# Moving the x transposes and the feed-forward product to other PSUM banks, with new tensor-engine waits

A Trainium2 kernel in raw Bass, reviewed for correctness before it was run.

## The reference

~~~python
import numpy as np
import jax
import jax.numpy as jnp
def _softmax(x, axis=-1):
    return jax.nn.softmax(x, axis=axis)
def _gelu(x):
    return jax.nn.gelu(x, approximate=True)
def _silu(x):
    return jax.nn.silu(x)
def _sigmoid(x):
    return jax.nn.sigmoid(x)
def _layernorm(x, axis=-1, eps=1e-05):
    m = jnp.mean(x, axis=axis, keepdims=True)
    v = jnp.var(x, axis=axis, keepdims=True)
    return (x - m) / jnp.sqrt(v + eps)
def _scatter_add(tgt, idx, src, axis=0):
    return tgt.at[idx].add(src)
def _segment_sum(src, seg, n):
    return jax.ops.segment_sum(src, seg, n)
kernel_name = 'mk_flamingo_gated_d1_seqx_r4_aa0103'
def setup_inputs(seed: int=0):
    np.random.seed(seed)
    _w = jnp.asarray
    def _rec_inputs():
        import jax
        import jax.numpy as jnp
        _rk = jax.random.key(seed)
        x = 0.0003765 + 1 * jax.random.normal(jax.random.fold_in(_rk, 1), (128, 128, 256), jnp.float32)
        _lenS = 128 - jax.random.randint(jax.random.fold_in(_rk, 7), (128,), 0, max(1, 128 // 4) + 1, jnp.int32)
        _lenS2 = 128 - jax.random.randint(jax.random.fold_in(_rk, 8), (128,), 0, max(1, 128 // 4) + 1, jnp.int32)
        _ctx_1024P = jax.random.normal(jax.random.fold_in(_rk, 11), (128, 16, 256), jnp.float32)
        _ctx_1024c = jax.random.dirichlet(jax.random.fold_in(_rk, 511), 0.3 * jnp.ones((16,), jnp.float32), (128, 128))
        _ctx_1024t = jnp.einsum('bsk,bkd->bsd', _ctx_1024c, _ctx_1024P)
        _ctx_1024t = _ctx_1024t * jax.lax.rsqrt(jnp.mean(jnp.square(_ctx_1024t)) + 1e-12) * 0.953939
        ctx_1024 = -0.000292821 + 1.00034 * (_ctx_1024t + 0.3 * jax.random.normal(jax.random.fold_in(_rk, 611), (128, 128, 256), jnp.float32))
        _validS = jnp.arange(128)[None, :] < _lenS[:, None]
        _validS2 = jnp.arange(128)[None, :] < _lenS2[:, None]
        _causal = jnp.tril(jnp.ones((128, 128), dtype=bool))
        mask_1x1xSxS2_ik0 = jnp.where(jnp.broadcast_to(_validS2[0:1, None, None, :], (1, 1, 128, 128)), 0, 1).astype(jnp.int32)
        _g = jax.random.normal(jax.random.fold_in(_rk, 9001), (2, 1), jnp.float32)
        _g = jnp.sign(_g) * jnp.maximum(jnp.abs(_g), 1.0) + (_g == 0) * 1.0
        g_xattn = _g[0]
        g_ffn = _g[1]
        return (x, ctx_1024, mask_1x1xSxS2_ik0, g_xattn, g_ffn)
    x, ctx_1024, mask_1x1xSxS2_ik0, g_xattn, g_ffn = _rec_inputs()
    def _L0_xattn_setup():
        import jax, jax.numpy as jnp
        import numpy as np
        HEADS = 16
        key = jax.random.key(seed)
        ks = jax.random.split(key, 8)
        N, S, E = (2, 512, 256)
        scale = 1.0 / np.sqrt(E)
        inp = {'values': jax.random.normal(ks[0], (N, S, E), jnp.float32), 'keys': jax.random.normal(ks[1], (N, S, E), jnp.float32), 'query': jax.random.normal(ks[2], (N, S, E), jnp.float32), 'mask': jnp.tril(jnp.ones((1, 1, S, S), jnp.int32)), 'Wv': jax.random.normal(ks[3], (E, E), jnp.float32) * scale, 'bv': jnp.zeros((E,), jnp.float32), 'Wk': jax.random.normal(ks[4], (E, E), jnp.float32) * scale, 'bk': jnp.zeros((E,), jnp.float32), 'Wq': jax.random.normal(ks[5], (E, E), jnp.float32) * scale, 'bq': jnp.zeros((E,), jnp.float32), 'Wo': jax.random.normal(ks[6], (E, E), jnp.float32) * scale, 'bo': jnp.zeros((E,), jnp.float32)}
        return inp
    _L0_xattn_all = _L0_xattn_setup()
    _L0_xattn_in = {k: v for k, v in _L0_xattn_all.items() if k in ('Wv', 'bv', 'Wk', 'bk', 'Wq', 'bq', 'Wo', 'bo')}
    del _L0_xattn_all
    def _L0_ffn_setup():
        import jax, jax.numpy as jnp
        import numpy as np
        D_MODEL = 256
        key = jax.random.key(seed)
        k_x, k_w, k_a1, k_a2 = jax.random.split(key, 4)
        x = jax.random.normal(k_x, (4, 512, D_MODEL), dtype=jnp.float32)
        weight = jax.random.normal(k_w, (D_MODEL, D_MODEL), dtype=jnp.float32) * 0.02
        aux_weight1 = jax.random.normal(k_a1, (D_MODEL, D_MODEL), dtype=jnp.float32) * 0.02
        aux_weight2 = jax.random.normal(k_a2, (D_MODEL, D_MODEL), dtype=jnp.float32) * 0.02
        bias = jnp.zeros((D_MODEL,), dtype=jnp.float32)
        return {'x': x, 'weight': weight, 'aux_weight1': aux_weight1, 'aux_weight2': aux_weight2, 'bias': bias}
    _L0_ffn_all = _L0_ffn_setup()
    _L0_ffn_in = {k: v for k, v in _L0_ffn_all.items() if k in ('weight', 'aux_weight1', 'aux_weight2', 'bias')}
    del _L0_ffn_all
    return {'x': x, 'ctx_1024': ctx_1024, 'mask_1x1xSxS2_ik0': mask_1x1xSxS2_ik0, 'g_xattn': g_xattn, 'g_ffn': g_ffn, 'L0_xattn_Wv': _L0_xattn_in['Wv'], 'L0_xattn_bv': _L0_xattn_in['bv'], 'L0_xattn_Wk': _L0_xattn_in['Wk'], 'L0_xattn_bk': _L0_xattn_in['bk'], 'L0_xattn_Wq': _L0_xattn_in['Wq'], 'L0_xattn_bq': _L0_xattn_in['bq'], 'L0_xattn_Wo': _L0_xattn_in['Wo'], 'L0_xattn_bo': _L0_xattn_in['bo'], 'L0_ffn_weight': _L0_ffn_in['weight'], 'L0_ffn_aux_weight1': _L0_ffn_in['aux_weight1'], 'L0_ffn_aux_weight2': _L0_ffn_in['aux_weight2'], 'L0_ffn_bias': _L0_ffn_in['bias']}
def reference(x, ctx_1024, mask_1x1xSxS2_ik0, g_xattn, g_ffn, L0_xattn_Wv, L0_xattn_bv, L0_xattn_Wk, L0_xattn_bk, L0_xattn_Wq, L0_xattn_bq, L0_xattn_Wo, L0_xattn_bo, L0_ffn_weight, L0_ffn_aux_weight1, L0_ffn_aux_weight2, L0_ffn_bias):
    import jax
    import jax.numpy as jnp
    def _L0_xattn_ref(values, keys, query, mask, Wv, bv, Wk, bk, Wq, bq, Wo, bo):
        import jax, jax.numpy as jnp
        import numpy as np
        HEADS = 16
        N, Lq, E = query.shape
        H = HEADS
        D = E // H
        v = (values @ Wv + bv).reshape(N, -1, H, D)
        k = (keys @ Wk + bk).reshape(N, -1, H, D)
        q = (query @ Wq + bq).reshape(N, Lq, H, D)
        energy = jnp.einsum('nqhd,nkhd->nhqk', q, k)
        neg = jnp.finfo(energy.dtype).min
        energy = jnp.where(mask == 0, neg, energy)
        attn = jax.nn.softmax(energy / jnp.sqrt(jnp.asarray(D, energy.dtype)), axis=-1)
        out = jnp.einsum('nhqk,nkhd->nqhd', attn, v).reshape(N, Lq, E)
        return out @ Wo + bo
    def _L0_ffn_ref(x, weight, aux_weight1, aux_weight2, bias):
        import jax, jax.numpy as jnp
        import numpy as np
        D_MODEL = 256
        h = jnp.einsum('btc,cd->btd', x, weight)
        h = jnp.einsum('btc,cd->btd', h, aux_weight1)
        h = jnp.einsum('btc,cd->btd', h, aux_weight2)
        return jnp.tanh(h + bias)
    x = x + jnp.tanh(g_xattn[0]) * _L0_xattn_ref(ctx_1024, ctx_1024, _layernorm(x, axis=-1), mask_1x1xSxS2_ik0, L0_xattn_Wv, L0_xattn_bv, L0_xattn_Wk, L0_xattn_bk, L0_xattn_Wq, L0_xattn_bq, L0_xattn_Wo, L0_xattn_bo)
    x = x + jnp.tanh(g_ffn[0]) * _L0_ffn_ref(_layernorm(x, axis=-1), L0_ffn_weight, L0_ffn_aux_weight1, L0_ffn_aux_weight2, L0_ffn_bias)
    return x
_drawn_inputs = setup_inputs
def setup_inputs(seed=0):
    import zlib
    import numpy as np
    out = dict(_drawn_inputs(seed))
    spreads = {'L0_xattn_bv': (0.0, 0.1),
     'L0_xattn_bk': (0.0, 0.1),
     'L0_xattn_bq': (0.0, 0.1),
     'L0_xattn_bo': (0.0, 0.1),
     'L0_ffn_bias': (0.0, 0.1)}
    factors = {}
    for name, (base, spread) in spreads.items():
        noise = np.random.default_rng([zlib.crc32(name.encode()), seed]).standard_normal(out[name].shape)
        drawn = base * np.exp(spread * noise) if base else spread * noise
        out[name] = jnp.asarray(drawn.astype(out[name].dtype))
    for name, factor in factors.items():
        out[name] = (out[name] * factor).astype(out[name].dtype)
    return out
~~~

## The kernel before

This version passed the check below.

Parts that the change does not touch are left out, as marked.

~~~python
from contextlib import ExitStack
import concourse.bass as bass
from concourse import mybir
F32 = mybir.dt.float32
F32R = mybir.dt.float32r
BF16 = mybir.dt.bfloat16
I32 = mybir.dt.int32
ACT = mybir.ActivationFunctionType
ALU = mybir.AluOpType
AX = mybir.AxisListType
P = 128
E = 256
KT = E // P
H = 16
D = E // H
G = 4
ROWS = 2 * D
SLOTS = H // G
PAIR = 2
TOK = PAIR * P
X_RING = 8
Y_RING = 4
V_RING = 3
EPS = 1e-5
FAR = 2.0 ** 100
def gated_xattn_block(nc, x, ctx, mask, g_xattn, g_ffn, Wv, bv, Wk, bk, Wq, bq, Wo, bo,
                      W1, W2, W3, b_ffn, out):
    NP = x.shape[0] // PAIR
    NB = NP * PAIR
    END = NP - 6
    x_v = x.rearrange("(p b) s e -> s p b e", b=PAIR)
    ctx_v = ctx.rearrange("(p b) s e -> s p b e", b=PAIR)
    out_v = out.rearrange("(p b) s e -> s p b e", b=PAIR)
    with ExitStack() as stack:
        def sb(name, shape, dt=F32):
            return stack.enter_context(nc.sbuf_tensor(name, shape, dt))
        def psum(name, shape):
            return stack.enter_context(nc.psum_tensor(name, shape, F32))
        def sem(name):
            return stack.enter_context(nc.semaphore(name))
        ident = sb("ident", [P, P])
        mask_i, mask_4 = sb("mask_i", [P, P], I32), sb("mask_4", [P, G, P], I32)
        far, far_T = sb("far", [P, P]), sb("far_T", [P, P])
        far_4, ident_4 = sb("far_4", [P, G, P], BF16), sb("ident_4", [P, ROWS], BF16)
        ident_sum = sb("ident_sum", [P, ROWS])
        wq_raw, wk_raw, wv_raw, wo_raw = (sb(n, [P, KT, E]) for n in ("wq_raw", "wk_raw", "wv_raw", "wo_raw"))
        w1_s, w2_s, w3_s = (sb(n, [P, KT, E]) for n in ("w1_s", "w2_s", "w3_s"))
        wq_s, wk_s, wv_s, wo_s, wf_s = (sb(n, [P, 2, KT, E], F32R) for n in ("wq_s", "wk_s", "wv_s", "wo_s", "wf_s"))
        bq_c, bk_c, bv_c = (sb(n, [P, KT]) for n in ("bq_c", "bk_c", "bv_c"))
        parity, one_row = sb("parity", [P, 2]), sb("one_row", [P, KT, 2])
        q_scale = sb("q_scale", [P, 2])
        q_bias, k_bias = sb("q_bias", [P, KT, 2]), sb("k_bias", [P, KT, 2])
        bv_wide = sb("bv_wide", [P, KT, P])
        bo_raw, bo_wide, bf_wide = sb("bo_raw", [1, E]), sb("bo_wide", [P, E]), sb("bf_wide", [P, E])
        ones_row = sb("ones_row", [1, P])
        c_eps, c_minus_half = sb("c_eps", [P, 2 * PAIR]), sb("c_minus_half", [P, 2 * PAIR])
        gates, tgates = sb("gates", [P, 2]), sb("tgates", [P, 2])
        x_in = [sb(f"x_in{i}", [P, PAIR, E]) for i in range(X_RING)]
        ctx_in = [sb(f"ctx_in{i}", [P, PAIR, E]) for i in range(2)]
        ctx_T = sb("ctx_T", [P, KT, TOK])
        xn, yn = sb("xn", [P, PAIR, E]), sb("yn", [P, PAIR, E])
        y_blocks, y_T = sb("y_blocks", [P, PAIR, E]), sb("y_T", [P, KT, TOK])
        xT, cT, yT, aT = (sb(n, [P, 2, KT, TOK], F32R) for n in ("xT", "cT", "yT", "aT"))
        q_aug = [sb(f"q_aug{i}", [P, PAIR, SLOTS, P]) for i in range(2)]
        k_aug = [sb(f"k_aug{i}", [P, PAIR, SLOTS, P]) for i in range(2)]
        v_ones = [sb(f"v_ones{i}", [P, PAIR, H, 2 * D]) for i in range(V_RING)]
        neg_max = sb("neg_max", [P, 2 * H])
        max_T = [sb(f"max_T{i}", [P, 2 * H]) for i in range(2)]
        probs = [sb(f"probs{i}", [P, G, SLOTS, P]) for i in range(2)]
        a_den = [sb(f"a_den{i}", [P, 2, KT, PAIR, P]) for i in range(2)]
        a_rows, den_wide, a_norm = (sb(n, [P, KT * TOK]) for n in ("a_rows", "den_wide", "a_norm"))
        den, den_r = sb("den", [P, 32]), sb("den_r", [P, 32])
        y = [sb(f"y{i}", [P, PAIR, E]) for i in range(Y_RING)]
        th = sb("th", [P, PAIR, E])
        stat6 = sb("stat6", [P, 3, PAIR, 6])
        stat2 = [sb(f"stat2{i}", [P, 2, PAIR, 2]) for i in range(2)]
        ln_t = sb("ln_t", [P, 5, 2 * PAIR])
        ln_v = sb("ln_v", [P, 5, PAIR])
        wT_s, w23_s, w123_s, wo_g = y[1], y[2], y[3], yn
        scratch_a = nc.dram_tensor("scratch_a", [2, P, KT * TOK], F32, kind="Internal").ap()
        scratch_r = nc.dram_tensor("scratch_r", [2 * G, KT * TOK], F32, kind="Internal").ap()
        scratch_y = nc.dram_tensor("scratch_y", [PAIR, P, E], F32, kind="Internal").ap()
        scratch_m = nc.dram_tensor("scratch_m", [2, 2 * H, P], F32, kind="Internal").ap()
        ps_s = psum("ps_s", [P, G, SLOTS, P])
        ps_x = psum("ps_x", [P, SLOTS, P])
        ps_m = [psum(f"ps_m{i}", [P, 512]) for i in range(3)]
        Q_EARLY = 5
        BANK = {"cT": 1, "xT": 0, "k": 0, "q": 0, "v": 1, "yT": 2, "o": 2, "f": 2}
        def bank(name, p):
            if p == 0 and name == "xT":
                return ps_m[2]
            if p < Q_EARLY and name == "q":
                return ps_m[1]
            if p == 0 and name == "v":
                return ps_x[:].rearrange("p s q -> p (s q)")
            if p >= NP - 3 and name == "o" or p == NP - 1 and name == "yT":
                return ps_m[1]
            if p >= NP - 5 and name == "yT" or p == NP - 1 and name == "f":
                return ps_m[0]
            return ps_m[BANK[name]]
        x_landed = [sem(f"x_landed{i}") for i in range(X_RING)]
        ctx_landed = [sem(f"ctx_landed{i}") for i in range(2)]
        y_stored = [sem(f"y_stored{i}") for i in range(Y_RING)]
        wk_landed, wq_landed, wv_landed, qk_bias_landed, mask_landed, gates_landed = (sem(n) for n in (
            "wk_landed", "wq_landed", "wv_landed", "qk_bias_landed", "mask_landed", "gates_landed"))
        ffn_landed, out_landed, bf_landed = sem("ffn_landed"), sem("out_landed"), sem("bf_landed")
        sa_landed, a_landed, den_landed, r_landed, wide_landed = (sem(n) for n in (
            "sa_landed", "a_landed", "den_landed", "r_landed", "wide_landed"))
        consts_ready, zeros_ready, ones_ready, spreads_ready, scales_ready, biases_ready = (sem(n) for n in (
            "consts_ready", "zeros_ready", "ones_ready", "spreads_ready", "scales_ready", "biases_ready"))
        w_high, wk_ready, wq_ready, wv_ready, far_ready, far_turned, farT_ready = (sem(n) for n in (
            "w_high", "wk_ready", "wq_ready", "wv_ready", "far_ready", "far_turned", "farT_ready"))
        product_done, product_kept, gates_ready, out_weight, bias_done, bo_ready, out_high, wo_ready, wf_ready, bv_ready = (
            sem(n) for n in ("product_done", "product_kept", "gates_ready", "out_weight", "bias_done", "bo_ready", "out_high",
                             "wo_ready", "wf_ready", "bv_ready"))
        (ctx_turned, cT_high, cT_ready, xT_done, xT_high, xT_ready, yT_done, yT_high, yT_ready, k_done, k_ready, q_done,
         q_ready, v_done, v_ready, o_done, y_ready, f_done, f_kept, f_biased, th_ready, th_gated, res_ready, stat1_ready,
         stat2_ready, recip_ready, a_norm_ready, aT_high, aT_ready, x_biased) = (sem(n) for n in (
             "ctx_turned", "cT_high", "cT_ready", "xT_done", "xT_high", "xT_ready", "yT_done", "yT_high", "yT_ready", "k_done",
             "k_ready", "q_done", "q_ready", "v_done", "v_ready", "o_done", "y_ready", "f_done", "f_kept", "f_biased", "th_ready",
             "th_gated", "res_ready", "stat1_ready", "stat2_ready", "recip_ready", "a_norm_ready", "aT_high", "aT_ready",
             "x_biased"))
        xn_ready, yn_ready = sem("xn_ready"), sem("yn_ready")
        (s_done, max_ready, max_turned, t_done, t_masked, probs_ready, pv_done, a_ready) = (sem(n) for n in (
            "s_done", "max_ready", "max_turned", "t_done", "t_masked", "probs_ready", "pv_done", "a_ready"))
        yn_stored, y_blocks_landed, y_turned = sem("yn_stored"), sem("y_blocks_landed"), sem("y_turned")
        max_stored = [sem(f"max_stored{i}") for i in range(2)]
        max_landed = [sem(f"max_landed{i}") for i in range(2)]
        ln_step, ln_v_step, x_step, y_step = sem("ln_step"), sem("ln_v_step"), sem("x_step"), sem("y_step")
        IDENT = 2
        RSTD = 8
        block = stack.enter_context(nc.Block())
        def wait(eng, semaphore, value):
            if value > 0:
                eng.wait_ge(semaphore, value)
        def is_pair(p):
            return 0 <= p < NP
        def is_batch(i):
            return 0 <= i < NB
        def yn_of(p):
            return ctx_in[0] if p == NP - 1 else yn
        def yT_of(p):
            return xT if p == NP - 1 else yT
        def th_of(p):
            return xn if p == NP - 1 else th
        def flat(a):
            return a.rearrange("p a b -> p (a b)")
        def heads_of(slot):
            return [(j, (slot // 2) * 2 * G + 2 * j + slot % 2) for j in range(G)]
        @block.sync
        def _(sp):
            def load_weight(dst, src, landed):
                sp.dma_start(dst[:], src.rearrange("(k p) n -> p k n", p=P)).then_inc(landed, 16)
            def load_column(dst, src, landed):
                sp.dma_start(dst[:], src.rearrange("(k p) -> p k", p=P), allow_slow_non_contiguous=True).then_inc(landed, 16)
            def load_x(p):
                wait(sp, y_ready, p - X_RING + 1)
                sp.dma_start(x_in[p % X_RING][:], x_v[:, p]).then_inc(x_landed[p % X_RING], 16)
            def load_ctx(p):
                wait(sp, ctx_turned, p - 1)
                if p == 0:
                    sp.dma_start(ctx_in[0][:], ctx_v[:, 0]).then_inc(ctx_landed[0], 16)
                    return
                for a in range(G):
                    rows = slice(a * 32, (a + 1) * 32)
                    sp.dma_start(ctx_in[p % 2][rows].rearrange("c n (b e) -> c (n b) e", e=64),
                                 ctx[PAIR * p:PAIR * (p + 1), :, a * 64:(a + 1) * 64].rearrange("n (b c) e -> c (n b) e", c=32)
                                 ).then_inc(ctx_landed[p % 2], 16)
            def load_first():
                load_x(0)
                load_ctx(0)
                load_weight(wq_raw, Wq, wq_landed)
                load_column(bk_c, bk, qk_bias_landed)
                load_column(bq_c, bq, qk_bias_landed)
                sp.dma_start(wv_raw[:], Wv.rearrange("(p k) n -> p k n", k=KT)).then_inc(wv_landed, 16)
                load_x(1)
                sp.dma_start(mask_i[:], mask[0, 0]).then_inc(mask_landed, 16)
                for r in range(G):
                    sp.dma_start(mask_4[r * ROWS:(r + 1) * ROWS], mask[0, 0].rearrange("(c i) k -> i c k", i=ROWS)).then_inc(mask_landed, 16)
                load_ctx(1)
                load_x(2)
                for j, src in enumerate((g_xattn, g_ffn)):
                    sp.dma_start(gates[:, j:j + 1], src.rearrange("(a n) -> a n", a=1).to_broadcast([P, 1])).then_inc(gates_landed, 16)
            def wo_rows(src, m):
                return src.rearrange("(m j a d) n -> m a j d n", m=KT, a=2, d=D)[m]
            def load_later():
                for dst, src in ((w2_s, W2), (w3_s, W3), (w1_s, W1)):
# ... lines 188 to 246 left out
            for t in range(NP):
# ... lines 248 to 262 left out
                if is_pair(t - 2):
                    write_reciprocals(t - 2)
                    read_a(t - 2)
                if is_pair(t - 4) and t - 4 <= END:
                    write_y(t - 4)
                read_max(2 * t + 1)
# ... lines 269 to 291 left out
        def _(pool):
# ... lines 293 to 327 left out
            def normalise_y(p):
                if p <= END + 1:
                    wait(pool, yn_stored, 16 * p)
                else:
                    pool.wait_ge(yT_done, p - 1 - END)
                pool.wait_ge(y_ready, p + 1)
                normalise(1, yn, y[p % Y_RING], yn_ready)
            def add_out_bias(p):
# ... lines 336 to 342 left out
                nc.gpsimd.tensor_tensor(flat(cT[:, 1]), flat(ctx_T[:]), flat(cT[:, 0]), ALU.subtract).then_inc(cT_ready, 1)
            def divide_a(p):
                pool.wait_ge(a_landed, 16 * (p + 1))
                pool.wait_ge(wide_landed, 16 * (p + 1))
                wait(pool, aT_ready, p)
                nc.gpsimd.tensor_tensor(a_norm[:], a_rows[:], den_wide[:], ALU.mult).then_inc(a_norm_ready, 1)
            def low_of_a(p):
                pool.wait_ge(aT_high, p + 1)
                wait(pool, o_done, p)
                nc.gpsimd.tensor_tensor(flat(aT[:, 1]), a_norm[:], flat(aT[:, 0]), ALU.subtract).then_inc(aT_ready, 1)
            def add_ffn_bias(p):
                if p == 0:
                    pool.wait_ge(bf_landed, 16)
                pool.wait_ge(f_kept, p + 1)
                nc.gpsimd.tensor_tensor(th[:], th[:], bf_wide[:].unsqueeze(1).to_broadcast([P, PAIR, E]), ALU.add).then_inc(f_biased, 1)
            def finish(p):
                pool.wait_ge(th_gated, p + 1)
                tile = flat(y[p % Y_RING][:])
                nc.gpsimd.tensor_tensor(tile, tile, flat(th[:]), ALU.add).then_inc(res_ready, 1)
            nc.gpsimd.memset(neg_max[:], 0.0).then_inc(zeros_ready, 1)
            pool.wait_ge(stat1_ready, 1)
            rstd(0)
            normalise_x(0)
            nc.gpsimd.memset(ones_row[:], 1.0).then_inc(ones_ready, 1)
            nc.gpsimd.memset(v_ones[0][:].rearrange("p a b c -> p (a b c)"), 1.0).then_inc(ones_ready, 1)
            pool.wait_ge(stat1_ready, 2)
            rstd(1)
            normalise_x(1)
            for i in range(1, V_RING):
                nc.gpsimd.memset(v_ones[i][:].rearrange("p a b c -> p (a b c)"), 1.0).then_inc(ones_ready, 1)
            for t in range(NP):
                if t > 0 and is_pair(t + 1):
                    low_of_ctx(t + 1)
                if is_pair(t - 6):
                    add_ffn_bias(t - 6)
                if is_pair(t - 3):
                    divide_a(t - 3)
                if is_pair(t - 6):
                    finish(t - 6)
                if is_pair(t - 2):
                    add_out_bias(t - 2)
                if t == NP - 1:
                    add_out_bias(t - 1)
                    add_out_bias(t)
                if is_pair(t + 2):
                    pool.wait_ge(stat1_ready, t + 3)
                if is_pair(t - 4):
                    pool.wait_ge(stat2_ready, t - 3)
                rstd(t + 2)
                if is_pair(t + 2):
                    normalise_x(t + 2)
                if is_pair(t - 4):
                    normalise_y(t - 4)
                if is_pair(t - 3):
                    low_of_a(t - 3)
            for p in range(NP - 4, NP - 1):
                pool.wait_ge(stat2_ready, p + 1)
                rstd(p + 6)
                normalise_y(p)
            pool.wait_ge(ln_v_step, 1)
            nc.gpsimd.tensor_tensor(ln_v[:, 1, :], ln_v[:, 0, :], c_minus_half[:, 0:PAIR], ALU.pow).then_inc(ln_v_step, 1)
        @block.tensor
        def _(pe):
            PARTS = ((0, 0), (0, 1), (1, 0))
            TERMS = [(k, a, b) for k in range(KT) for a, b in PARTS]
            def transposes(dst, src):
                for k in range(KT):
                    for b in range(PAIR):
                        last = nc.tensor.transpose(dst[:, k * TOK + b * P:k * TOK + (b + 1) * P], src[:, b, k * P:(k + 1) * P], ident[:])
                return last
            def project_T(dst, w, src):
                for m in range(KT):
                    for n, (k, a, b) in enumerate(TERMS):
                        last = nc.tensor.matmul(dst[:, m * TOK:(m + 1) * TOK], w[:, a, k, m * P:(m + 1) * P], src[:, b, k, :],
                                                start=(n == 0), stop=(n == len(TERMS) - 1))
                return last
            def project(dst, src, w):
                for i in range(PAIR):
                    for n, (k, a, b) in enumerate(TERMS):
                        last = nc.tensor.matmul(dst[:, i * E:(i + 1) * E], src[:, a, k, i * P:(i + 1) * P], w[:, b, k, :],
                                                start=(n == 0), stop=(n == len(TERMS) - 1))
                return last
            def turn_first_ctx():
                pe.wait_ge(ctx_landed[0], 16)
                for k in range(KT):
                    for b in range(PAIR):
                        last = nc.tensor.transpose(bank("cT", 0)[:, k * TOK + b * P:k * TOK + (b + 1) * P],
                                                   ctx_in[0][:, b, k::KT], ident[:])
                last.then_inc(ctx_turned, 1)
            def turn_x(p):
                wait(pe, k_ready, p)
                pe.wait_ge(xn_ready, PAIR * (p + 1))
                transposes(bank("xT", p), xn).then_inc(xT_done, 1)
            def turn_y(p):
                pe.wait_ge(k_ready, NP)
                wait(pe, yT_ready, p if p < NP - 1 else 0)
                pe.wait_ge(yn_ready, PAIR * (p + 1))
                for k in range(KT):
                    for b in range(PAIR):
                        last = nc.tensor.transpose(bank("yT", p)[:, k * TOK + b * P:k * TOK + (b + 1) * P],
                                                   yn_of(p)[:, b, k::KT], ident[:])
                last.then_inc(yT_done, 1)
            def make_k(p):
                if p == 0:
                    pe.wait_ge(wk_ready, 1)
                if p > 0:
                    pe.wait_ge(xT_ready, p + 1)
                if p >= Q_EARLY:
                    pe.wait_ge(q_ready, p + 1)
                pe.wait_ge(cT_ready, p + 1)
                project_T(bank("k", p), wk_s, cT).then_inc(k_done, 1)
            def make_q(p):
                if p == 0:
                    pe.wait_ge(wq_ready, 1)
                if p == 1:
                    pe.wait_ge(q_ready, 1)
                if 1 < p < Q_EARLY:
                    pe.wait_ge(v_ready, p)
                pe.wait_ge(xT_ready, p + 1)
                project_T(bank("q", p), wq_s, xT).then_inc(q_done, 1)
            def make_v(p, part):
                if p == 0:
                    pe.wait_ge(wv_ready, 1)
                    pe.wait_ge(cT_ready, 1)
                if 0 < p < Q_EARLY:
                    pe.wait_ge(q_ready, p + 1)
                if p >= Q_EARLY:
                    pe.wait_ge(v_ready, p)
                    pe.wait_ge(cT_ready, p + 1)
                dst = bank("v", p)
                products = [(i, n) for i in range(PAIR) for n in range(len(TERMS))]
                first = 9 if p < Q_EARLY else 7
                for i, n in products[:first] if part == 0 else products[first:]:
                    k, a, b = TERMS[n]
                    last = nc.tensor.matmul(dst[:, i * E:(i + 1) * E], cT[:, a, k, i * P:(i + 1) * P], wv_s[:, b, k, :],
                                            start=(n == 0), stop=(n == len(TERMS) - 1))
                if part == 1:
                    last.then_inc(v_done, 1)
            def make_o(p):
                if p == 0:
                    pe.wait_ge(wo_ready, 1)
                if p < END + 2:
                    wait(pe, f_kept, p - 1)
                elif p == END + 2:
                    pe.wait_ge(f_biased, p - 1)
                else:
                    pe.wait_ge(v_ready, NP)
                    pe.wait_ge(y_ready, p)
                pe.wait_ge(aT_ready, p + 1)
                project(bank("o", p), aT, wo_s).then_inc(o_done, 1)
            def make_f(p):
                if p == 0:
                    pe.wait_ge(wf_ready, 1)
                if p < NP - 4:
                    pe.wait_ge(y_ready, p + 2)
                elif p < NP - 1:
                    pe.wait_ge(f_biased, p)
                pe.wait_ge(yT_ready, p + 1)
                project(bank("f", p), yT_of(p), wf_s).then_inc(f_done, 1)
            def scores(i):
                p, n = i // 2, i % 2
                pe.wait_ge(k_ready, p + 1)
                pe.wait_ge(q_ready, p + 1)
                if i == 1:
                    pe.wait_ge(max_ready, 1)
                wait(pe, t_masked, i - 1)
                for s in range(SLOTS):
                    for j in range(G):
                        rows = slice(j * ROWS, (j + 1) * ROWS)
                        nc.tensor.matmul(ps_s[:, j, s, :], q_aug[p % 2][rows, n, s, :], k_aug[p % 2][rows, n, s, :],
                                         start=(s == 0), stop=False, tile_position=(j * ROWS, 0), skip_group_check=True)
                for r in range(G):
                    rows = slice(r * ROWS, (r + 1) * ROWS)
                    for c in range(G):
                        last = nc.tensor.matmul(ps_s[c * ROWS:(c + 1) * ROWS, r], ident_4[rows, :],
                                                far_4[rows, c, :].unsqueeze(1).to_broadcast([ROWS, SLOTS, P]), start=False, stop=True,
                                                tile_position=(r * ROWS, c * ROWS), skip_group_check=True)
                last.then_inc(s_done, 1)
            def scores_T(i):
                p, n = i // 2, i % 2
                pe.wait_ge(max_landed[i % 2], 32 * (i // 2 + 1))
                if i < NB - 1:
                    pe.wait_ge(max_ready, i + 2)
                else:
                    pe.wait_ge(t_masked, i)
                for s in range(SLOTS):
                    for j in range(G):
                        rows = slice(j * ROWS, (j + 1) * ROWS)
                        last = nc.tensor.matmul(ps_s[:, j, s, :], k_aug[p % 2][rows, n, s, :], q_aug[p % 2][rows, n, s, :],
                                                start=True, stop=True, tile_position=(j * ROWS, 0))
                last.then_inc(t_done, 1)
            def weigh_values(i):
                p, n = i // 2, i % 2
                pe.wait_ge(v_ready, p + 1)
                pe.wait_ge(probs_ready, i + 1)
                wait(pe, a_ready, i)
                for s in range(SLOTS):
                    for j, h in heads_of(s):
                        last = nc.tensor.matmul(ps_x[j * ROWS:(j + 1) * ROWS, s, :], v_ones[p % V_RING][:, n, h, :],
                                                probs[i % 2][:, j, s, :], start=True, stop=True, tile_position=(0, j * ROWS))
                last.then_inc(pv_done, 1)
            def turn_weight(w):
                for k in range(KT):
                    for j in range(KT):
                        last = nc.tensor.transpose(ps_m[2][:, j * E + k * P:j * E + (k + 1) * P], w[:, k, j * P:(j + 1) * P], ident[:])
                last.then_inc(product_done, 1)
            def multiply(w_T, rhs, rows):
                for m in range(KT):
                    for k in range(KT):
                        last = nc.tensor.matmul(ps_m[2][:, m * E:(m + 1) * E], w_T[:, k, rows[m]], rhs[:, k, :],
                                                start=(k == 0), stop=(k == KT - 1))
                last.then_inc(product_done, 1)
            def product(stage):
                if stage == 0:
                    pe.wait_ge(v_ready, 1)
                    pe.wait_ge(ffn_landed, 16 * 3)
                    turn_weight(w2_s)
                if stage == 1:
                    pe.wait_ge(product_kept, 1)
                    multiply(wT_s, w3_s, [slice(m * P, (m + 1) * P) for m in range(KT)])
                if stage == 2:
                    pe.wait_ge(product_kept, 2)
                    turn_weight(w1_s)
                if stage == 3:
                    pe.wait_ge(product_kept, 3)
                    multiply(wT_s, w23_s, [slice(m, E, KT) for m in range(KT)])
                if stage == 4:
                    pe.wait_ge(product_kept, 4)
                    pe.wait_ge(out_landed, 16 * (4 * KT + 1))
                    pe.wait_ge(bv_ready, 1)
                    pe.wait_ge(ones_ready, 1)
                    o = ps_m[2][:, 0:E]
                    nc.tensor.matmul(o, ones_row[:], bo_raw[:], start=True, stop=False)
                    for k in range(KT):
                        last = nc.tensor.matmul(o, bv_wide[:, k, :], wo_raw[:, k, :], start=False, stop=(k == KT - 1))
                    last.then_inc(bias_done, 1)
            pe.wait_ge(consts_ready, IDENT)
            turn_first_ctx()
            make_k(0)
            turn_x(0)
            make_v(0, 0)
            make_v(0, 1)
            make_q(0)
            pe.wait_ge(v_ready, 1)
# ... lines 587 to 589 left out
            for t in range(NP):
                for half in range(2):
# ... lines 592 to 596 left out
                    if half == 0:
                        if is_pair(t - 4):
                            make_o(t - 4)
                        if t + 1 < Q_EARLY:
                            make_q(t + 1)
                    else:
                        if t == NP - 1:
                            weigh_values(i - 2)
                        if t + 1 < Q_EARLY:
                            make_v(t + 1, 0)
                        elif is_pair(t + 1):
                            make_k(t + 1)
                    if is_batch(i - 1):
                        scores_T(i - 1)
                    if half == 0:
                        if t + 1 < Q_EARLY:
                            make_k(t + 1)
                        elif is_pair(t + 1):
                            make_q(t + 1)
                            make_v(t + 1, 0)
                    else:
                        if is_pair(t + 1):
                            make_v(t + 1, 1)
# ... lines 620 to 643 left out
        def _(act):
# ... lines 645 to 647 left out
            def high_of_ctx(p):
                wait(act, k_done, p)
                wait(act, v_done, p)
                high(cT, flat(ctx_T[:]) if p > 0 else bank("cT", 0)[:], ctx_turned, p + 1, cT_high)
            def high_of_x(p):
                wait(act, q_done, p)
                high(xT, bank("xT", p)[:], xT_done, p + 1, xT_high)
            def high_of_y(p):
                wait(act, f_done, p if p < NP - 1 else 0)
                if p <= END:
                    high(yT, flat(y_T[:]), y_turned, p + 1, yT_high)
                else:
                    high(yT_of(p), bank("yT", p)[:], yT_done, p - END, yT_high)
            def high_of_a(p):
                wait(act, o_done, p)
# ... lines 663 to 669 left out
            def spread_k(p):
                act.wait_ge(k_done, p + 1)
                wait(act, t_done, 2 * (p - 1))
                spread(k_aug[p % 2], bank("k", p), parity, k_bias, k_ready)
            def spread_q(p):
                act.wait_ge(q_done, p + 1)
# ... lines 676 to 695 left out
            def keep_f(p):
                act.wait_ge(f_done, p + 1)
                wait(act, res_ready, p)
                nc.scalar.activation(flat(th[:]), bank("f", p)[:], ACT.Copy).then_inc(f_kept, 1)
            def tanh(p):
                act.wait_ge(f_biased, p + 1)
# ... lines 702 to 724 left out
            for t in range(NP):
# ... lines 726 to 729 left out
                if is_pair(t - 6):
                    tanh(t - 6)
                    gate(t - 6)
                if t >= Q_EARLY:
                    keep_v(t)
                if is_pair(t - 3):
# ... lines 736 to 738 left out
                if is_batch(2 * t - 1):
                    exponents(2 * t - 1)
                if t + 1 < Q_EARLY:
                    spread_k(t + 1)
                if is_batch(2 * t - 2):
# ... lines 744 to 746 left out
                if is_pair(t - 5):
                    high_of_y(t - 5)
                if t + 1 >= Q_EARLY and is_pair(t + 1):
                    spread_k(t + 1)
                if t + 1 < Q_EARLY:
                    keep_v(t + 1)
                if is_pair(t + 2):
                    high_of_x(t + 2)
                    high_of_ctx(t + 2)
                if is_pair(t - 5) and t - 5 < END:
                    keep_f(t - 5)
                if t == 2:
# ... lines 759 to 762 left out
            exponents(NB - 2)
            tanh(END)
            keep_a(NB - 2)
            exponents(NB - 1)
# ... lines 767 to 781 left out
        def _(dve):
# ... lines 783 to 814 left out
            def keep_product(stage):
                if stage < 4:
                    dst = (wT_s, w23_s, wT_s, w123_s)[stage]
                    dve.wait_ge(product_done, stage + 1)
                    nc.vector.tensor_copy(flat(dst[:]), ps_m[2][:]).then_inc(product_kept, 1)
                if stage == 0:
                    dve.wait_ge(out_landed, 16 * (4 * KT + 1))
# ... lines 822 to 825 left out
                if stage == 4:
                    dve.wait_ge(bias_done, 1)
                    nc.vector.tensor_scalar(bo_wide[:], ps_m[2][:, 0:E], tgates[:, 0:1], None, ALU.mult).then_inc(bo_ready, 1)
            def low(dst, src, high_ready, count, ready):
                dve.wait_ge(high_ready, count)
                nc.vector.tensor_tensor(flat(dst[:, 1]), src, flat(dst[:, 0]), ALU.subtract).then_inc(ready, 1)
            def turn_ctx(p):
                dve.wait_ge(ctx_landed[p % 2], 16 * G * (p // 2) + (16 if p % 2 == 0 else 16 * G))
                wait(dve, cT_ready, p)
                nc.vector.transpose(ctx_T[:].rearrange("p k (g c) -> p g k c", c=32),
                                    ctx_in[p % 2][:].rearrange("p n (b r k) -> p (n b) k r", k=KT, r=32)).then_inc(ctx_turned, 1)
            def low_of_ctx(p):
                low(cT, flat(ctx_T[:]) if p > 0 else bank("cT", 0)[:], cT_high, p + 1, cT_ready)
            def low_of_x(p):
                low(xT, bank("xT", p)[:], xT_high, p + 1, xT_ready)
            def low_of_y(p):
                low(yT_of(p), flat(y_T[:]) if p <= END else bank("yT", p)[:], yT_high, p + 1, yT_ready)
            def turn_y(p):
                dve.wait_ge(y_blocks_landed, 16 * G * (p + 1))
# ... lines 845 to 872 left out
            def add_residual(p):
                dve.wait_ge(o_done, p + 1)
                dve.wait_ge(x_biased, p + 1)
                wait(dve, y_stored[p % Y_RING], 16 * (p // Y_RING))
                nc.vector.tensor_tensor(flat(y[p % Y_RING][:]), bank("o", p)[:], flat(x_in[p % X_RING][:]), ALU.add).then_inc(y_ready, 1)
            def moments_of_y(p):
                dve.wait_ge(y_ready, p + 1)
                dve.wait_ge(ln_step, RSTD * (p + 5))
                wait(dve, stat2_ready, p)
# ... lines 882 to 899 left out
            def bias_f(p):
                if p == END:
                    dve.wait_ge(res_ready, p)
                dve.wait_ge(f_done, p + 1)
                if END < p < NP - 1:
                    dve.wait_ge(res_ready, p)
                nc.vector.tensor_tensor(flat(th_of(p)[:]).rearrange("p (a b) -> p a b", a=PAIR), bank("f", p)[:].rearrange("p (a b) -> p a b", a=PAIR),
# ... lines 907 to 957 left out
            for t in range(NP):
                if t > 0 and is_pair(t + 1):
                    low_of_x(t + 1)
                if is_pair(t + 3):
                    stats_of_x(t + 3, 0)
                    stats_of_x(t + 3, 1)
                if t > 0 and is_pair(t + 2):
                    moments_of_x(t + 2)
                if is_batch(2 * t):
# ... lines 967 to 994 left out
            reciprocals(y1)
            bias_f(END)
            mask_transposed(NB - 1)
            divide_last_a(y2)
            add_residual(y3)
            moments_of_y(y3)
            low_of_last_a(y2)
            finish_last(END)
            low_of_y(y4)
            divide_last_a(y1)
# ... lines 1005 to 1028 left out
_INS = ["x", "ctx_1024", "mask_1x1xSxS2_ik0", "g_xattn", "g_ffn", "L0_xattn_Wv", "L0_xattn_bv", "L0_xattn_Wk",
        "L0_xattn_bk", "L0_xattn_Wq", "L0_xattn_bq", "L0_xattn_Wo", "L0_xattn_bo", "L0_ffn_weight",
        "L0_ffn_aux_weight1", "L0_ffn_aux_weight2", "L0_ffn_bias"]
def kernel(**inputs):
# ... lines 1033 to 1037 left out
    for name in _INS:
        a = np.ascontiguousarray(inputs[name])
        arrays[f"in_{name}"] = a
        args.append(nc.dram_tensor(f"in_{name}", a.shape, mybir.dt.from_np(a.dtype), kind="ExternalInput").ap())
    shape = np.shape(inputs["x"])
    args.append(nc.dram_tensor("out_0", shape, F32, kind="ExternalOutput").ap())
    gated_xattn_block(nc, *args)
    r = run_bass_kernel_spmd(nc, [arrays], core_ids=[0])
    return r.results[0]["out_0"]
~~~

## The change

The change rebalances the three working PSUM banks in the steady state. From pair 6 on, the transposes of normalised x move from `ps_m[0]` to `ps_m[2]`, and the feed-forward product of pairs below `END` moves from `ps_m[2]` to `ps_m[0]`. An x transpose then no longer waits for the k projection of the pair before it to be drained. The waits of `turn_x`, `make_q`, `make_o` and `make_f` are rewritten so that each writer waits for the reader of its bank's previous contents.

~~~diff
--- before.py
+++ after.py
@@ -90,8 +90,12 @@
             if p == 0 and name == "xT":
                 return ps_m[2]
             if p < Q_EARLY and name == "q":
                 return ps_m[1]
+            if p > Q_EARLY and name == "xT":
+                return ps_m[2]
+            if p < END and name == "f":
+                return ps_m[0]
             if p == 0 and name == "v":
                 return ps_x[:].rearrange("p s q -> p (s q)")
             if p >= NP - 3 and name == "o" or p == NP - 1 and name == "yT":
                 return ps_m[1]
@@ -429,9 +433,12 @@
                         last = nc.tensor.transpose(bank("cT", 0)[:, k * TOK + b * P:k * TOK + (b + 1) * P],
                                                    ctx_in[0][:, b, k::KT], ident[:])
                 last.then_inc(ctx_turned, 1)
             def turn_x(p):
-                wait(pe, k_ready, p)
+                if p <= Q_EARLY:
+                    wait(pe, k_ready, p)
+                else:
+                    pe.wait_ge(y_ready, p - 5)
                 pe.wait_ge(xn_ready, PAIR * (p + 1))
                 transposes(bank("xT", p), xn).then_inc(xT_done, 1)
             def turn_y(p):
                 pe.wait_ge(k_ready, NP)
@@ -457,8 +464,10 @@
                 if p == 1:
                     pe.wait_ge(q_ready, 1)
                 if 1 < p < Q_EARLY:
                     pe.wait_ge(v_ready, p)
+                if p >= Q_EARLY:
+                    wait(pe, f_kept, p - 6)
                 pe.wait_ge(xT_ready, p + 1)
                 project_T(bank("q", p), wq_s, xT).then_inc(q_done, 1)
             def make_v(p, part):
                 if p == 0:
@@ -481,9 +490,10 @@
             def make_o(p):
                 if p == 0:
                     pe.wait_ge(wo_ready, 1)
                 if p < END + 2:
-                    wait(pe, f_kept, p - 1)
+                    if p + 5 > Q_EARLY:
+                        pe.wait_ge(xT_ready, p + 6)
                 elif p == END + 2:
                     pe.wait_ge(f_biased, p - 1)
                 else:
                     pe.wait_ge(v_ready, NP)
@@ -492,9 +502,11 @@
                 project(bank("o", p), aT, wo_s).then_inc(o_done, 1)
             def make_f(p):
                 if p == 0:
                     pe.wait_ge(wf_ready, 1)
-                if p < NP - 4:
+                if p < END:
+                    pe.wait_ge(k_ready, p + 7)
+                elif p == END:
                     pe.wait_ge(y_ready, p + 2)
                 elif p < NP - 1:
                     pe.wait_ge(f_biased, p)
                 pe.wait_ge(yT_ready, p + 1)
~~~

## The check

The check is the build for the chip, then a run in the instruction-level simulator with its race detector on. The run must end, and the outputs must be finite and agree with the reference within bounds. The ways it can end:

A. it passes
B. a data race: two accesses to the same memory (SBUF, PSUM or DRAM) that nothing orders, a PSUM bank conflict among them
C. a semaphore race: a wait that different increments can meet, or an increment or clear that is not ordered with a wait and can change what the wait sees
D. deadlock or hang: instructions wait on each other for ever, whether the build finds the cycle, the simulator stops, or the run times out
E. NaN or inf turns up in an output or on the way
F. wrong values: finite, but they differ from the reference by more than the check allows
G. a read of memory that was never written or still holds another tile's data, or an access out of bounds
H. the build refuses the kernel: no space, an operand or instruction that the hardware rules do not allow, or a check of the builder such as low-precision accumulation
I. the chip stops the program with an error

## The review, before the run

The shape is x (128, 128, 256), so `NP` = 64, `NB` = 128, `END` = 58 and `Q_EARLY` = 5. Only the tensor engine's waits and the bank map changed. The work is to check each bank's hand-offs and then each new wait's target against the increments that exist.

**ps_m[2], steady state.** In trip t the PE writes o(t-4) and later xT(t+2).
- xT(p) over o(p-6): `pe.wait_ge(y_ready, p - 5)` means `add_residual(p-6)` has read the bank. For p = 6 this is `y_ready` >= 1, and o(0) is issued in the same trip, t = 4. Safe.
- o(p) over xT(p+5): `pe.wait_ge(xT_ready, p + 6)`. `low_of_x` increments `xT_ready` after waiting on `xT_high`, so both the ACT read and the DVE read are covered. The first case is p = 1, target 7, which is xT(6). Safe while xT(p+5) exists.
- The setup products used this bank before o(0). That hand-off is unchanged, and xT(6) comes after o(0).

**ps_m[0], steady state.** The order is q(t+1), k(t+1), f(t-5), then q(t+2).
- k over q keeps `pe.wait_ge(q_ready, p + 1)`.
- f(p) over k(p+6): `pe.wait_ge(k_ready, p + 7)`. For p = 0 the target is 7, and k(6) is made at t = 5. The largest case is p = 57, target 64, which equals the number of k pairs.
- q(p) over f(p-7): `wait(pe, f_kept, p - 6)`. For p = 7 the target is 1. For p = 63 it is 57, and `keep_f` gives 58 increments.
- xT(5) stays in `ps_m[0]`. It keeps the `k_ready` wait, and `make_q(5)` waits for `xT_ready` >= 6.

**Cycles inside a trip.** DVE starts trip t with `low_of_x(t + 1)`, and ACT ran `high_of_x(t + 1)` in trip t-1. The new wait in `make_o(t-4)` therefore looks backwards and does not need the later `scores_T(2t-1)`. The old `make_f` already waited for `y_ready` >= t-3 in trip t, so the new `turn_x` target is reachable if, as its old `k_ready` wait implies, it sits late in half 1. The omitted lines leave a little doubt here.

**Last trips, the least trustworthy place.** The guard in `make_o` is still `if p < END + 2:`, so it covers p up to 59. The loop calls `make_o(t - 4)` for every t from 4 on, and t = 63 gives p = 59. The inner test 59 + 5 > 5 holds, so the PE executes `pe.wait_ge(xT_ready, 65)`.

The increments of `xT_ready` come from `low(xT, ..., xT_high, p + 1, xT_ready)`, one per pair. The main loop guards it with `is_pair(t + 1)`, so t = 1..62 gives pairs 2..63; pairs 0 and 1 are done before the loop. The total is 64.

An extra increment in hidden lines is not plausible: before pair 63's it would release `make_q`, which waits for `xT_ready` >= p+1, too early. The last pair borrows the `xT` buffer for yT, but `low_of_y` signals `yT_ready` instead.

The previous case, p = 58 at t = 62, needs 64 and is met by xT(63). For p = 59 there is no xT(64). The old wait at the same point was `f_kept` >= 58, and `keep_f` under `t - 5 < END` supplies exactly 58. The new wait cannot be satisfied. The PE stops in the first half of the last trip, and ACT, DVE, Pool and the stores then wait on it. The Trainium skill's "Debugging Trainium Hangs" lists an unsatisfiable semaphore wait as a basic cause of a hang.

The bank's real predecessor for o(59) is o(58), so the natural wait there is `y_ready` >= 59.

**Other classes.** Every earlier hand-off is ordered, so no race should be reported before the stop. Tile shapes, dtypes and matmul flags are unchanged. The tail's reuse of `ps_m[0]` by yT(59) after f(57) would need its own check, but the PE never reaches it.

Chances: A 3%, B 4%, C 1%, D 89%, E 0.5%, F 1%, G 0.5%, H 0.5%, I 0.5%.

Forecast: D.

## The result

The version deadlocked.

~~~text
DeadlockException: Deadlock detected!
simulate(): machine quiescent with 13 timeline(s) still parked — deadlock:
  core 0 I-19471: parked on SemWait { wait: SyncWait { sync_type: semaphore, id: 156, ant_name: Some("xT_ready"), wait_mode: sem_ge_imm, wait_value: Some(65), wait_reg: None }, receive_overhead_ns: 12 }
  core 0 I-22737: parked on SemWait { wait: SyncWait { sync_type: semaphore, id: 166, ant_name: Some("o_done"), wait_mode: sem_ge_imm, wait_value: Some(60), wait_reg: None }, receive_overhead_ns: 4 }
  core 0 I-26111: parked on SemWait { wait: SyncWait { sync_type: semaphore, id: 166, ant_name: Some("o_done"), wait_mode: sem_ge_imm, wait_value: Some(60), wait_reg: None }, receive_overhead_ns: 11 }
  core 0 I-2768: parked on SemWait { wait: SyncWait { sync_type: semaphore, id: 185, ant_name: Some("max_turned"), wait_mode: sem_ge_imm, wait_value: Some(128), wait_reg: None }, receive_overhead_ns: 0 }
  core 0 I-5407: parked on SemWait { wait: SyncWait { sync_type: semaphore, id: 175, ant_name: Some("stat2_ready"), wait_mode: sem_ge_imm, wait_value: Some(60), wait_reg: None }, receive_overhead_ns: 35 }
  core 0 I-5409: parked on DeviceAcquire { device: Engine { engine: Pool, component: WAIT_STAGE }, role: OTHER, parts: DeviceParts { mask: 65535, mode: 0 } }
  core 0 I-5411: parked on DeviceAcquire { device: Engine { engine: Pool, component: WAIT_STAGE }, role: OTHER, parts: DeviceParts { mask: 65535, mode: 0 } }
  core 0 I-5413: parked on DeviceAcquire { device: Engine { engine: Pool, component: WAIT_STAGE }, role: OTHER, parts: DeviceParts { mask: 65535, mode: 0 } }
  core 0 I-5415: parked on DeviceAcquire { device: Engine { engine: Pool, component: WAIT_STAGE }, role: OTHER, parts: DeviceParts { mask: 65535, mode: 0 } }
  core 0 I-5417: parked on DeviceAcquire { device: Engine { engine: Pool, component: WAIT_STAGE }, role: OTHER, parts: DeviceParts { mask: 65535, mode: 0 } }
  core 0 I-5419: parked on DeviceAcquire { device: Engine { engine: Pool, component: WAIT_STAGE }, role: OTHER, parts: DeviceParts { mask: 65535, mode: 0 } }
  core 0 I-5421: parked on DeviceAcquire { device: Engine { engine: Pool, component: WAIT_STAGE }, role: OTHER, parts: DeviceParts { mask: 65535, mode: 0 } }
  core 0 I-5424: parked on DeviceAcquire { device: Engine { engine: Pool, component: WAIT_STAGE }, role: OTHER, parts: DeviceParts { mask: 65535, mode: 0 } }
[cut]
~~~

## The repair

A later version passed the same check. Against the failing version:

~~~diff
--- before.py
+++ after.py
@@ -486,19 +486,19 @@
                     last = nc.tensor.matmul(dst[:, i * E:(i + 1) * E], cT[:, a, k, i * P:(i + 1) * P], wv_s[:, b, k, :],
                                             start=(n == 0), stop=(n == len(TERMS) - 1))
                 if part == 1:
                     last.then_inc(v_done, 1)
             def make_o(p):
                 if p == 0:
                     pe.wait_ge(wo_ready, 1)
                 if p < END + 2:
                     if p + 5 > Q_EARLY:
-                        pe.wait_ge(xT_ready, p + 6)
+                        pe.wait_ge(xT_ready, min(p + 6, NP))
                 elif p == END + 2:
                     pe.wait_ge(f_biased, p - 1)
                 else:
                     pe.wait_ge(v_ready, NP)
                     pe.wait_ge(y_ready, p)
                 pe.wait_ge(aT_ready, p + 1)
                 project(bank("o", p), aT, wo_s).then_inc(o_done, 1)
             def make_f(p):
                 if p == 0:
~~~

## Why

**The fault.** The new wait in `make_o` asks for a pair that does not exist:

    if p < END + 2:
        if p + 5 > Q_EARLY:
            pe.wait_ge(xT_ready, p + 6)

With `NP` = 64 and `END` = `NP - 6` = 58, the outer test admits p up to 59. In half 0 of trip t the tensor engine calls `make_o(t - 4)`, so trip 63, the last, calls `make_o(59)`. The target there is 59 + 6 = 65.

`xT_ready` is raised once per pair, by `low_of_x`. The DVE loop line `if t > 0 and is_pair(t + 1):` covers pairs 2 to 63, which is 62 increments. Pairs 0 and 1 are handled in lines left out. That makes 64. The trip before, p = 58, asks for 64 and is served. The 65th would belong to xT(64), which is never made.

**The tool's message.** This is not a ring of waits. The waiter is the tensor engine before o(59), and no instruction in the printed code holds the missing increment.

The first printed entry is `xT_ready` with `wait_value: Some(65)`. Among the visible waits only `make_o(59)` can ask for that, since `make_k` and `make_q` ask for at most 64.

The rest follows. o(59) would bring `o_done` to 60.
- `add_residual(59)` on DVE waits for `o_done` 60, which fits one of the two `o_done` entries. The other fits `high_of_a(60)` on ACT, whose wait is `wait(act, o_done, p)`; its call lies in lines left out.
- Without `add_residual(59)` there are no moments of y(59). Pool in trip 63 then stays at `pool.wait_ge(stat2_ready, t - 3)`, which is 60, as printed. The Pool `WAIT_STAGE` entries are queued on that engine.
- The `max_turned` 128 entry asks for the count `NB`, that of the last batch, and so appears to be downstream too, but the lines that raise it are left out.

**The repair.** One line changes: `pe.wait_ge(xT_ready, min(p + 6, NP))`. At p = 59 the target becomes 64. The tensor engine already met that value at p = 58, so the capped wait orders nothing new. For p = 1 to 58 the target is as before.

**Cure or silence.** xT(63) is the last x transpose, so o(59)'s predecessor in `ps_m[2]` is o(58). Its reader is `add_residual(58)`, which raises `y_ready` to 59. An order for that pair already exists in visible lines:
1. Pool in trip 62 runs `normalise_y(58)`, which has `pool.wait_ge(y_ready, p + 1)`, that is 59.
2. Pool then runs `low_of_a(59)` in the same trip, which raises `aT_ready` to 60.
3. `make_o(59)` has `pe.wait_ge(aT_ready, p + 1)`, that is 60.

So o(59) cannot overtake the read of o(58). The repair is a cure. The later version passed with the race detector on.

The bank map, `turn_x`, `make_q` and `make_f` are untouched by the repair and had no part in the fault.

**Not settled.** Whether dropping the wait for p = 59 altogether, or putting `y_ready` 59 there, would also pass is not run.

## On a chip

Yes: a semaphore wait whose count is never reached stops the tensor engine on hardware too, and the other engines behind it, until the execution timeout. This rests on the Trainium skill's "Debugging Trainium Hangs", which names unsatisfiable waits as a cause of hangs, and on the increment count in the code; no chip run is shown.

## The review in hindsight

The review was right. The step that decided it was evaluating the new wait at the last p that the kept guard admits: 59 + 6 = 65 against 64 increments from `low_of_x`. It also named the point of the stop, half 0 of trip 63, and the first parked entry agrees.

One remark was looser. It offered "the natural wait there is `y_ready` >= 59" for o(59) over o(58) without checking whether that order was already present. It is: `normalise_y(58)` waits for `y_ready` 59 on Pool in trip 62, `low_of_a(59)` follows it in Pool's program order, and `make_o(59)` waits for `aT_ready` 60. The cap in the repair therefore suffices, although it adds no order at p = 59. This does not touch the forecast.

The review left yT(59) after f(57) in `ps_m[0]` open. The repaired run raised no race there.

## What to carry to other kernels

When a wait is changed to look ahead to a later pair, as in `p + 6`, evaluate it at the last trip that its guard admits and compare the value with the total number of increments. A guard kept from the old wait may admit trips for which the new wait has no partner. Before capping or dropping such a wait, find the buffer's real predecessor in the tail and trace what orders its reader; another wait of the same instruction may already carry that order.
